# A change to a kernel

A Trainium2 kernel in raw Bass. Each change is traced through the code before it is run; then its result is given, and at the end why.

## The inputs

From the reference program:

~~~python
kernel_name = 'mk_gnn_preln_d4_gnn_r32_3f9e62'
~~~

The reference program's inputs, by name, type and shape:

~~~text
x: float32 [3125, 64]
src: int32 [53125]
dst: int32 [53125]
edge_attr_32: float32 [53125, 32]
edge_attr_64: float32 [53125, 64]
edge_weight: float32 [53125]
edge_weight_n2: float32 [53125]
L0_gnn_u: float32 [16, 1]
L0_gnn_W1: float32 [97, 128]
L0_gnn_b1: float32 [128]
L0_gnn_W2: float32 [128, 64]
L0_gnn_b2: float32 [64]
L1_gnn_W: float32 [64, 512]
L1_gnn_att_src: float32 [8, 64]
L1_gnn_att_dst: float32 [8, 64]
L1_gnn_bias: float32 [64]
L2_gnn_W1_msg: float32 [192, 64]
L2_gnn_b1_msg: float32 [64]
L2_gnn_W2_msg: float32 [64, 64]
L2_gnn_b2_msg: float32 [64]
L2_gnn_W1_upd: float32 [128, 64]
L2_gnn_b1_upd: float32 [64]
L2_gnn_W2_upd: float32 [64, 64]
L2_gnn_b2_upd: float32 [64]
L3_gnn_W: float32 [64, 64]
L3_gnn_b: float32 [64]
L3_gnn_deg_coeff: float32 [2]
L3_gnn_coeff_param: float32 [3]
L3_gnn_scale_param: float32 [1]
~~~

## The kernel

This version passes the check below. Parts that the changes do not touch are left out, as marked.

~~~python
import concourse.bass as bass
from concourse import mybir
# ... lines 3 to 8 stand in the diff
AX = mybir.AxisListType
P = 128
N = 3125
E = 53125
NT = 25
NP = NT * P
M = N + E
J = 440
L = P * J
SORT_W = 512
SORT_L = P * SORT_W
CP = L // SORT_W
TB = 44
NBLK = J // TB
RING = 2
BIG = 3.4028235e38
KEY_ONE = 1 << 28
D = 64
H = 8
WIN = 16
NWIN = 196
ACC_W = 200
IB = 12
BODIES = 54
ITEMS = IB * BODIES
IBW = 16
# ... lines 35 to 40 stand in the diff
FLAT = TB + 1
SETTLE = 10
EARLY = TB // 2
LEFT = 6
ROUNDS = NBLK // RING
# ... lines 46 to 50 left out
LAST = ((0, 24), (24, 12), (36, 8))
# ... lines 52 to 54 left out
PAIRS = [(2 * i, min(2, NT - 2 * i)) for i in range((NT + 1) // 2)]
def pairs_of(group):
    w, n = group
    return (n + 1) // 2, D * min(n, 2)
def pair_cols(t, w, n, k):
    return t[:, w + 2 * k:w + min(2 * k + 2, n), :].rearrange("p w d -> p (w d)")
# ... lines 61 to 66 stand in the diff
    def __init__(self, name, sb, dram):
        self.name = name
        self.keep = sb("keep" + name, [P, J])
        self.after = sb("after" + name, [P, J])
# ... lines 71 to 76 left out
        self.key = dram("key" + name, (SORT_L,), I32)
# ... lines 78 to 80 left out
def build(nc, a, out):
    top = ExitStack()
    with top:
        K = Kern()
        K.nc, K.a, K.out = nc, a, out
        K.semaphores, K.gathers = [], []
        def sb(n, s, d=F32):
            return top.enter_context(nc.sbuf_tensor(n, s, d))
        def dram(n, s, d=F32):
            return nc.dram_tensor(n, s, d, kind="Internal").ap()
        K.ident = sb("ident", [P, P])
        K.x = sb("x", [P, NT, D])
        K.hn = sb("hn", [P, NT, D])
        K.by_src = Order("s", sb, dram)
        K.by_dst = Order("d", sb, dram)
        K.meta = sb("meta", [P, J, 2], I32)
        K.st = sb("st", [P, D])
        K.nodes = sb("nodes", [P, J])
        K.keepc = sb("keepc", [CP, SORT_W])
        K.nxc = sb("nxc", [CP, 1])
        K.nmc = sb("nmc", [CP, 2])
        K.node0c = sb("node0c", [CP, 1], I32)
        K.nodec = sb("nodec", [CP, SORT_W])
        K.base = sb("base", [P, J])
        K.co = sb("co", [P, 5])
        K.co_parts = sb("co_parts", [P, 8])
        K.item_out = sb("item_out", [1, BODIES, IBW], I32)
        K.body_w = sb("body_w", [1, BODIES], I32)
        K.item_slot = sb("item_slot", [1, BODIES, IBW], I32)
        K.item_first = sb("item_first", [1, BODIES], I32)
        K.srct = sb("srct", [P, J], I32)
        K.cid = sb("cid", [P, SORT_W], I32)
        K.pcol = sb("pcol", [P, 1], I32)
        K.iot = sb("iot", [P, NP])
        K.sums0 = dram("sums0", (L, D))
        K.sums2 = dram("sums2", (L, D))
        K.sums3 = dram("sums3", (L, D))
        K.rowsd = dram("rowsd", (P, J, RE), I32)
        K.recp = dram("recp", (L, RE), I32)
        K.pairs = dram("pairs", (SORT_L,), I32)
        K.share = dram("share", (NP,))
        K.tab1 = dram("tab1", (NP, R1))
        K.tab2 = dram("tab2", (2 * NP, R2))
# ... lines 124 to 129 stand in the diff
                K.first = FirstList(first)
                sort_sources(K)
                layer0_pass(K)
            layer0_finish(K)
            with nc.sbuf_tensor("F", [P, H, SORT_W], F32) as K.F, \
                    nc.sbuf_tensor("item_rel", [P, ITEMS], F32) as K.item_rel, \
                    nc.sbuf_tensor("sel", [P, 4, ITEMS], F32) as K.sel:
                with nc.sbuf_tensor("atp", [P, J, 2 * H], F32) as K.atp, Phase(K, "l1g") as rows:
                    K.l1 = SourceRows(rows)
# ... lines 139 to 141 left out
                with nc.sbuf_tensor("acc", [P, ACC_W, D + 1], F32) as K.acc, Phase(K, "l1t") as tail:
# ... lines 143 to 147 left out
            with nc.sbuf_tensor("wh", [P, NT, R3], F32) as K.wh:
                with Phase(K, "l2o") as ph:
# ... lines 150 to 152 left out
                with Phase(K, "l3o") as ph:
                    T = Layer3Tail(ph)
                    layer3_gather(K, T)
# ... lines 156 to 162 stand in the diff
        if after != n + 1:
            sp.sem_clear(range(first, n + 1))
# ... lines 165 to 171 stand in the diff
    def __enter__(self):
        return self
    def __exit__(self, kind, *rest):
        if kind is None and self.meet:
# ... lines 176 to 192 left out
class Phase:
    def __init__(self, K, name):
        self.K, self.nc, self.name, self.st = K, K.nc, name, ExitStack()
# ... lines 196 to 200 left out
    def sb(self, n, s, d=F32):
        return self.st.enter_context(self.nc.sbuf_tensor(f"{self.name}_{n}", s, d))
    def ps(self, n, s=(P, 512), d=F32):
        return self.st.enter_context(self.nc.psum_tensor(f"{self.name}_{n}", list(s), d))
    def sem(self, n):
        s = self.nc.alloc_semaphore(name=f"{self.name}_{n}")
        self.K.semaphores.append(s)
        return s
    def gather_sem(self, n):
        return self.K.gathers.pop(0) if self.K.gathers else (self.sem(n), 0)
    def sems(self, *names):
        return [self.sem(n) for n in names]
class FirstList:
    def __init__(self, ph):
# ... lines 215 to 217 left out
        self.ranked, self.loaded, ph.K.by_src.indexed = ph.sems("ranked", "loaded", "indexed")
def sort_sources(K):
    nc = K.nc
    W = SORT_W
    with Phase(K, "sorts") as ph:
        raw = ph.sb("raw", [P, W], I32)
        X = [ph.sb("x0", [P, W]), ph.sb("x1", [P, W])]
# ... lines 225 to 230 left out
        loaded, step, turned, copied, done_, stored = ph.sems("loaded", "step", "turned", "copied", "done", "stored")
# ... lines 232 to 237 left out
        with Step(nc, pool_ahead=True) as block:
            @block.gpsimd
            def _(pool):
# ... lines 241 to 246 left out
                nc.gpsimd.affine_select(out=K.ident[:, :], in_=K.ident[:, :], compare_op=ALU.not_equal, fill=1.0,
                                        base=0, pattern=[[-1, P]], channel_multiplier=1).then_inc(framed, 1)
# ... lines 249 to 269 left out
            def _(pe):
                for i in range(AHEAD):
                    edges.project(nc, pe, i)
                pe.wait_ge(framed, 1)
                for m in range(len(turns)):
                    turn_blocks(nc, pe, turns[m], banks, K.ident[:, :], step, turned)
                    for i in units_after(m):
                        edges.project(nc, pe, i)
# ... lines 278 to 334 left out
def sort_network(v, dve, X, banks, side, sgn, flip, neg, step, copied, turns):
# ... lines 336 to 338 left out
    ready = None
# ... lines 340 to 388 left out
    m, c, ready, d = turn
# ... lines 390 to 396 left out
    m, c, ready, d = turn
# ... lines 398 to 401 left out
def sort_destinations(K):
    nc = K.nc
    W = SORT_W
    with Phase(K, "sortd") as ph:
        raw = ph.sb("raw", [P, W], I32)
        node = ph.sb("node", [P, 2, W], I32)
        other = ph.sb("other", [P, 2, W], I32)
        X = [ph.sb("x0", [P, 2 * W]), ph.sb("x1", [P, 2 * W])]
# ... lines 410 to 415 left out
        loaded, step, turned, copied, done_, stored = ph.sems("loaded", "step", "turned", "copied", "done", "stored")
        turns = []
        with Step(nc, pool_ahead=True) as block:
# ... lines 419 to 434 left out
            def _(pe):
                for m in range(len(turns)):
                    turn_blocks(nc, pe, turns[m], banks, K.ident[:, :], step, turned)
            @block.scalar
            def _(act):
                for m in range(len(turns)):
                    keep_partners(nc, act, turns[m], banks, side, turned, copied)
            @block.sync
            def _(sp):
                sp.dma_start(raw[:, :], K.a["nodesd"].rearrange("(p f) -> p f", p=P)).then_inc(loaded, 16)
                sp.dma_start(other[:, 0, :], K.a["srcs"].rearrange("(p f) -> p f", p=P)).then_inc(loaded, 16)
                sp.dma_start(other[:, 1, :], K.a["edge_bits"].rearrange("(p f) -> p f", p=P)).then_inc(loaded, 16)
                sp.wait_ge(done_, 1)
                sp.dma_start(K.pairs.rearrange("(p f) -> p f", p=P), node[:, 0, :]).then_inc(stored, 16)
                sp.dma_start(K.by_dst.key.rearrange("(p f) -> p f", p=P), node[:, 1, :]).then_inc(stored, 16)
                sp.wait_ge(stored, 32)
# ... lines 451 to 458 left out
        self.stored = [ph.sem(f"edges_stored{s}") for s in range(STAGES)]
        self.blank, self.laid, self.listed, self.projected, self.kept, self.done = ph.sems(
            "edge_blank", "laid", "listed", "projected", "kept", "edges_done")
# ... lines 462 to 476 left out
        for (first, _), landed in zip(LOADS, self.fetched):
# ... lines 478 to 514 left out
def list_setup(K, by):
    nc = K.nc
    with Phase(K, "set" + by.name) as ph:
# ... lines 518 to 527 left out
        node = ph.sb("node", [P, J])
# ... lines 529 to 531 left out
        turned = ph.sb("turned", [P, J + 1])
# ... lines 533 to 542 left out
        rows = [ph.ps(f"rows{i}", (P, 3 * 512)).rearrange("p (w j) -> p w j", j=512) for i in range(2)]
        after_p = ph.ps("after_p")
        keyed, loaded, hot, fetched, counted, begun, shifted, stored, blank = ph.sems(
# ... lines 546 to 551 left out
        keep, after, node0, fk, nm = by.keep, by.after, by.node0, by.fk, by.nm
        with Step(nc, pool_ahead=True) as block:
# ... lines 554 to 566 left out
            def _(dve):
# ... lines 568 to 635 left out
                for w, n in groups:
# ... lines 637 to 639 left out
                    v.scalar_tensor_tensor(held[:, ws], K.iot[:, ws], f[:, 0:1], past[:, ws], ALU.is_gt, ALU.subtract).then_inc(hot, 1)
# ... lines 641 to 658 left out
            def _(pe):
                for t, (w, n) in enumerate(groups):
                    pe.wait_ge(hot, t + 1)
                    if t >= 2:
                        pe.wait_ge(counted, t - 1)
                    for i in range(n):
                        last = nc.tensor.matmul(rows[t % 2][:, i, 0:J + 1], held[:, (w + i) * P:(w + i + 1) * P], turned[:, :],
                                                start=True, stop=True)
                    last.then_inc(fetched, 1)
# ... lines 668 to 670 left out
def rounds(engine, body, n=None):
    body(0, True)
    with engine.Fori(1, n or NBLK // RING) as it:
        body(it, False)
class Ring:
    def __init__(self, ph, width, dt=F32, size=RING, rows=True):
        self.size = size
        self.rows = ph.sb("rows", [P, size, TB, width], dt) if rows else None
        gathered = [ph.gather_sem(f"gathered{s}") for s in range(size)]
        self.gathered = [sem for sem, base in gathered]
        self.base = [base for sem, base in gathered]
# ... lines 682 to 693 stand in the diff
            nc.gpsimd.indirect_dma_start(
                out=ring.rows[:, s, j, :], out_offset=None, in_=table,
                in_offset=bass.IndirectOffsetOnAxis(ap=index(b, s, j), axis=axis)
            ).then_inc(landed, 16)
def pieces(ring, last):
    whole = [(b, 0, TB, ring.gathered[b % RING], ring.base[b % RING] + (b // RING + 1) * TB * 16) for b in range(NBLK - 1)]
    return whole + [(NBLK - 1, c, n, sem, base + n * 16) for (c, n), (sem, base) in zip(LAST, last)]
def seg_masks(v, keep, js, kb, mb=None, nb=None, mk=None):
    v.tensor_copy(kb[:, :], keep[:, js])
# ... lines 703 to 712 left out
def layer0_pass(K):
    nc = K.nc
    half = D // 2
    with Phase(K, "l0g") as ph:
        rows = ph.sb("rows", [P, J, R0], I32)
        K.bound = ph.sb("bound", [P, J])
        gathered = [ph.sem(f"gathered{b}") for b in range(NBLK)]
        K.gathers, K.recent = [(k, TB * 16) for k in gathered], list(gathered)
        begun = ph.sem("begun")
        list_setup(K, K.by_src)
        with Step(nc, pool_ahead=True) as block:
            @block.gpsimd
            def _(pool):
                pool.wait_ge(K.edges.done, 1)
                pool.wait_ge(K.by_src.indexed, 1)
                pool.sem_inc(begun, 1)
                for j in range(J):
                    nc.gpsimd.indirect_dma_start(
                        out=rows[:, j, :], out_offset=None, in_=K.a["rec_s"],
                        in_offset=bass.IndirectOffsetOnAxis(ap=K.by_src.ent[:, j:j + 1], axis=0)
                    ).then_inc(gathered[j // TB], 16)
# ... lines 734 to 744 left out
def layer0_sums(K, rows, gathered):
    nc = K.nc
    half = D // 2
    with Phase(K, "l0s") as ph:
# ... lines 749 to 752 left out
        sums = ph.sb("sums", [P, TB, D])
        blank, filled, scanned, packed = ph.sems("blank", "filled", "scanned", "packed")
        stored = ph.sem("stored")
        out = K.sums0.rearrange("(p j) d -> p j d", p=P)
        with Step(nc, pool_ahead=True) as block:
            @block.sync
            def _(sp):
                for b in range(NBLK):
                    sp.wait_ge(packed, b + 1)
                    sp.dma_start(out[:, b * TB:(b + 1) * TB, :], sums[:, :, :]).then_inc(stored, 16)
                K.edges.wait_stored(sp)
                sp.wait_ge(stored, NBLK * 16)
            @block.scalar
            def _(act):
                def fill(b):
                    s, js = b % RING, slice(b * TB, (b + 1) * TB)
# ... lines 769 to 815 left out
def collect(K, by, table, nsum, res, pool_ahead=False):
    nc = K.nc
    with Phase(K, "col" + table.tensor.name) as ph:
# ... lines 819 to 830 left out
        ready, begun, made, pm, got = ph.sems("ready", "begun", "made", "pm", "got")
        K.recent = K.recent + [got]
        nm, fk, end = by.nm, by.fk, by.end
        with Step(nc, pool_ahead) as block:
            @block.gpsimd
            def _(pool):
                pool.wait_ge(ready, 1)
                pool.sem_inc(begun, 1)
                for w in range(NT):
                    nc.gpsimd.indirect_dma_start(out=res[:, w, :], out_offset=None, in_=table,
                                                 in_offset=bass.IndirectOffsetOnAxis(ap=end[:, w:w + 1], axis=0)).then_inc(got, 16)
            @block.tensor
            def _(pe):
# ... lines 844 to 849 left out
                for w in range(NT):
                    last = nc.tensor.matmul(bp[w // 7][:, w % 7 * (D + 1):(w % 7 + 1) * (D + 1)], sel[:, w * P:(w + 1) * P], car[:, :],
# ... lines 852 to 901 left out
def node_dense(K, name, feat, F, w1, hid, func, b1, w2, put, w1d=None, pool_ahead=False, send=None, after=None):
# ... lines 903 to 905 left out
    with Phase(K, name) as ph:
# ... lines 907 to 912 left out
        turned, moved, second, used = ph.sems("turned", "moved", "second", "used")
        two = w2 is not None
        if two:
            first, acted = ph.sems("first", "acted")
        if two or w1 is not None:
            loaded = ph.sem("loaded")
        nl = (w1 is not None) + 2 * two
        C = D if two else hid
# ... lines 921 to 990 left out
            def _(dve):
                for t, (w, n) in enumerate(groups):
                    dve.wait_ge(second, t + 1)
                    put(nc.vector, slice(w, w + n), pc[t % 2][:, 0:n * C].rearrange("p (w c) -> p w c", c=C)).then_inc(used, 1)
                    if after is not None:
                        nc.vector.drain()
                        after(nc.vector, slice(w, w + n), n)
class Normalise:
    def __init__(self, K, ph):
        self.K = K
# ... lines 1001 to 1033 left out
            def _(act):
                act.wait_ge(self.spread, 1)
                nc.scalar.sqrt(var[:, :], var[:, :]).then_inc(self.rooted, 1)
def layer0_finish(K):
# ... lines 1038 to 1044 left out
        loaded = ph.sem("loaded")
# ... lines 1046 to 1051 left out
            def _(sp):
                sp.dma_start(b2[:, :], K.a["L0_gnn_b2"].unsqueeze(0).to_broadcast([P, D])).then_inc(loaded, 16)
                sp.dma_start(u0[:, :], K.a["L0_gnn_u"][0:1, :].to_broadcast([P, 1])).then_inc(loaded, 16)
# ... lines 1055 to 1080 left out
    with Phase(K, "t1") as ph:
        W = ph.sb("W", [D, H, D])
# ... lines 1083 to 1085 left out
        tab = ph.sb("tab", [P, NT, R1])
        loaded = ph.sem("loaded")
        with Step(nc, True) as block:
            @block.sync
            def _(sp):
                sp.dma_start(W[:, :, :], K.a["L1_gnn_W"].rearrange("k (h c) -> k h c", h=H)).then_inc(loaded, 16)
                for i, n in enumerate(("L1_gnn_att_src", "L1_gnn_att_dst")):
                    sp.dma_start(at[:, i], K.a[n].unsqueeze(0).to_broadcast([D, H, D])).then_inc(loaded, 16)
# ... lines 1094 to 1114 left out
            def _(sp):
                sp.wait_ge(past, 1)
                renew_semaphores(K, sp)
                sp.wait_ge(tabled, 16 * NG)
                sp.sem_inc(renewed, 1)
class EdgeRows:
    def __init__(self, ph):
        had = len(ph.K.semaphores)
        self.ring = Ring(ph, RE, I32)
        self.ordered = ph.sem("ordered")
        self.stored = [ph.sem(f"stored{s}") for s in range(RING)]
        self.past, self.tabled, self.renewed = ph.sems("past", "tabled", "renewed")
        self.sems = ph.K.semaphores[had:]
def store_edges(K, nc, pool, cols, s, count):
    pool.wait_ge(K.rows.ring.gathered[s], count)
    nc.gpsimd.dma_start(K.rowsd[:, cols, :], K.rows.ring.rows[:, s]).then_inc(K.rows.stored[s], 16)
def early_edges(K, first, n):
    nc = K.nc
    ring = K.rows.ring
    with Step(nc, meet=False) as block:
        @block.gpsimd
        def _(pool):
            if first == RING * TB:
                pool.wait_ge(K.rows.ordered, 1)
                K.edges.wait_stored(pool)
                pool.sem_inc(ring.begun, 1)
            else:
                pool.sem_inc(K.rows.past, 1)
            for c in range(first, first + n):
# ... lines 1144 to 1147 left out
                ).then_inc(ring.gathered[s], 16)
def remaining_edges(K):
    nc = K.nc
    ring, stored = K.rows.ring, K.rows.stored
    with Step(nc, meet=False) as block:
        @block.gpsimd
        def _(pool):
            def gather(b, it, s, between):
                pool.wait_ge(stored[s], (it - 1) * 16)
                pool.sem_inc(ring.begun, 1)
                for j in range(TB):
# ... lines 1159 to 1163 left out
                    ).then_inc(ring.gathered[s], 16)
            def store(it, s):
                store_edges(K, nc, pool, slice((it * RING + s) * TB, (it * RING + s + 1) * TB), s, it * TB * 16)
            for c in range(2 * RING * TB - LEFT, 2 * RING * TB):
                nc.gpsimd.indirect_dma_start(
                    out=ring.rows[:, 1, c % TB, :], out_offset=None, in_=K.recp,
                    in_offset=bass.IndirectOffsetOnAxis(ap=K.by_dst.ent[:, c:c + 1], axis=0)
                ).then_inc(ring.gathered[1], 16)
            for it in range(2, ROUNDS):
                gather(it * RING, it, 0, (it - 1, 1))
                gather(it * RING + 1, it, 1, (it, 0))
            gather(0, ROUNDS, 0, (ROUNDS - 1, 1))
            gather(1, ROUNDS, 1, None)
def src_to_tiles(K):
    nc = K.nc
    with Phase(K, "s2t") as ph:
        keyc = ph.sb("keyc", [CP, SORT_W], I32)
# ... lines 1181 to 1196 stand in the diff
                dve.wait_ge(loaded, 32)
                v.tensor_scalar(nodei[:, :], keyc[:, :], 13, None, ALU.logical_shift_right)
                v.tensor_scalar(srci[:, :], keyc[:, :], 0xFFF, None, ALU.bitwise_and)
                v.tensor_scalar(nxt[:, :], nxt[:, :], 12, 1, ALU.logical_shift_right, ALU.bitwise_and)
                v.drain()
                v.tensor_scalar(keyc[:, :], keyc[:, :], 12, 1, ALU.logical_shift_right, ALU.bitwise_and)
# ... lines 1203 to 1208 stand in the diff
                v.tensor_copy(K.node0c[:, :], nodei[:, 0:1])
                v.drain()
                v.tensor_tensor(K.nmc[:, 0:1], K.keepc[:, 0:1], same[:, :], ALU.mult)
                v.tensor_tensor(K.nmc[:, 1:2], K.nxc[:, :], same[:, :], ALU.mult)
                dve.wait_ge(turned, 1)
                v.tensor_copy(K.srct[:, :].rearrange("q (p g) -> q g p", g=4),
                              turn[:, :].rearrange("q (g p) -> q g p", g=4)[:, :, 0:CP])
            @block.tensor
            def _(pe):
                pe.wait_ge(ready, 1)
                for g in range(4):
                    last = nc.tensor.transpose(turn[:, g * P:g * P + CP], srcf[:, g * P:(g + 1) * P], K.ident[0:CP, 0:CP])
                last.then_inc(turned, 1)
class SourceRows:
    def __init__(self, ph):
# ... lines 1224 to 1232 stand in the diff
            pool.wait_ge(K.rows.renewed, 1)
            def ready(b, s, it):
                if it:
# ... lines 1236 to 1251 stand in the diff
        key = ph.sb("key", [P, J], I32)
        loaded = ph.sem("loaded")
        with Step(nc, True) as block:
            @block.sync
            def _(sp):
                sp.dma_start(key[:, :], K.by_dst.key[0:L].rearrange("(p j) -> p j", p=P)).then_inc(loaded, 16)
            @block.vector
            def _(dve):
                dve.wait_ge(loaded, 16)
                nc.vector.tensor_scalar(K.by_dst.ent[:, :], key[:, :], 0xFFFF, None, ALU.bitwise_and)
                nc.vector.drain().then_inc(K.rows.ordered, 1)
def layer1_softmax(K):
    nc = K.nc
    W = SORT_W
    with Phase(K, "l1s") as ph:
        A = ph.sb("A", [CP, 2 * H, W])
        F = K.F[0:CP]
        first = ph.sb("first", [P, R1])
# ... lines 1270 to 1274 left out
        last = ph.sb("last", [CP, H])
# ... lines 1276 to 1280 left out
        turned, taken, got, made, crossed, ready, expd, begin, begun = ph.sems(
            "turned", "taken", "got", "made", "crossed", "ready", "expd", "begin", "begun")
        with Step(nc, True) as block:
            @block.gpsimd
            def _(pool):
                pool.wait_ge(begin, 1)
                pool.sem_inc(begun, 1)
                nc.gpsimd.indirect_dma_start(out=first[0:CP, :], out_offset=None, in_=K.tab1,
                                             in_offset=bass.IndirectOffsetOnAxis(ap=K.node0c[:, 0:1], axis=0)).then_inc(got, 16)
            @block.tensor
            def _(pe):
                for s in range(RING):
                    pe.wait_ge(K.l1.kept[s], NBLK // RING)
                for r in range(2 * H):
# ... lines 1295 to 1298 left out
                    lt.then_inc(turned, 1)
                pe.wait_ge(made, 1)
                for i in range(2):
                    nc.tensor.matmul(small[0:H, i * P:i * P + CP], nmb[:, i, :], K.ident[0:CP, 0:CP], start=True, stop=True)
                nc.tensor.transpose(small[0:H, 2 * P:2 * P + CP], last[:, :], K.ident[0:CP, 0:CP]).then_inc(crossed, 1)
                pe.wait_ge(made, 2)
# ... lines 1305 to 1310 left out
            def _(act):
                for h in range(H):
                    act.wait_ge(ready, h + 1)
                    nc.scalar.activation(F[:, h, :], F[:, h, :], ACT.Exp).then_inc(expd, 1)
                for s in range(RING):
                    act.wait_ge(K.l1.stored[s], NBLK // RING * 16)
# ... lines 1317 to 1386 left out
def layer1_items(K):
    nc = K.nc
    HI = ITEMS // 2
    with Phase(K, "l1i") as ph:
# ... lines 1391 to 1398 left out
        first = ph.sb("first", [1, BODIES])
        slot = ph.sb("slot", [1, ITEMS])
        place = ph.sb("place", [1, ITEMS])
# ... lines 1402 to 1405 left out
        far, loaded, compared, counted, selected, spread = ph.sems(
            "far", "loaded", "compared", "counted", "selected", "spread")
        with Step(nc, act_ahead=True) as block:
            @block.sync
            def _(sp):
                st = K.by_dst.startd.rearrange("(w s) -> w s", s=WIN)
                sp.wait_ge(far, 1)
                with nc.allow_non_contiguous_dma(reason="one value per window"):
                    sp.dma_start(wst[:, 0:1], st[1:1 + P, 0:1]).then_inc(loaded, 16)
                    sp.dma_start(wst[0:NWIN - 1 - P, 1:2], st[1 + P:NWIN, 0:1]).then_inc(loaded, 16)
# ... lines 1416 to 1483 left out
def layer1_spread(K, T):
    nc = K.nc
    HI = ITEMS // 2
    with Phase(K, "l1x") as ph:
        bank = [ph.ps(f"bank{i}") for i in range(4)]
        spread, kept = ph.sems("spread", "kept")
        with Step(nc, True) as block:
            @block.sync
            def _(sp):
                sp.dma_start(T.bias[:, :], K.a["L1_gnn_bias"].unsqueeze(0).to_broadcast([P, D])).then_inc(T.biased, 16)
                sp.dma_start(T.W2[:, :].rearrange("k (i d) -> k i d", i=2),
                             K.a["L2_gnn_W1_msg"][D:3 * D, :].rearrange("(i k) d -> k i d", i=2)).then_inc(T.loaded, 16)
                sp.dma_start(T.b2[:, 0:D], K.a["L2_gnn_b1_msg"].unsqueeze(0).to_broadcast([P, D])).then_inc(T.loaded, 16)
                sp.wait_ge(T.blank, 1)
                for i in range(2):
                    sp.dma_start(T.W[i * D:(i + 1) * D, :, i * D:(i + 1) * D],
                                 K.a["L1_gnn_W"].rearrange("k (h c) -> k h c", h=H)).then_inc(T.loaded, 16)
# ... lines 1501 to 1512 left out
            def _(pe):
                for n in range(2 * H):
                    if n >= 4:
                        pe.wait_ge(kept, n - 3)
                    h, i = n // 2, n % 2
                    for g in range(4):
                        lt = nc.tensor.matmul(bank[n % 4][:, 0:HI], K.F[0:CP, h, g * P:(g + 1) * P],
                                              K.sel[0:CP, g, i * HI:(i + 1) * HI], start=(g == 0), stop=(g == 3))
                    lt.then_inc(spread, 1)
            @block.scalar
            def _(act):
                for n in range(2 * H):
                    h, i = n // 2, n % 2
                    act.wait_ge(spread, n + 1)
                    nc.scalar.copy(K.item_ex[:, h, i * HI:(i + 1) * HI], bank[n % 4][:, 0:HI]).then_inc(kept, 1)
def layer1_sums(K):
    nc = K.nc
    with Phase(K, "l1a") as ph:
        g = ph.sb("g", [P, 2, (IB + 1) * (D + 1)])
        place = ph.ps("place", (P, 512))[:, 0:2 * IB * WIN].rearrange("p (b i w) -> p b i w", b=2, i=IB)
        ranks = ph.ps("ranks", (P, 512))[:, 0:WIN]
        wt = ph.sb("wt", [P, 2, IB, H, WIN])
        zero = K.cid[0:1, :].bitcast(BF16)[:, 0:512]
        pa = [ph.ps(f"pa{b}", (P, IB * P)) for b in range(2)]
        used = [t[:, :].rearrange("p (w d) -> p w d", d=P)[:, :, 0:D + 1] for t in pa]
        fetched = [ph.sem(f"fetched{b}") for b in range(2)]
        weighed, multiplied, added, zeroed = ph.sems("weighed", "multiplied", "added", "zeroed")
        with Step(nc, True) as block:
            @block.sync
            def _(sp):
                sp.wait_ge(zeroed, 1)
                def body(it, first):
                    for b in range(2):
                        n = it * 2 + b
                        t, = values(nc, K.item_first[0:1, bass.ds(n, 1)], mybir.EngineType.SP, J - IB)
                        if not first:
                            sp.wait_ge(multiplied, n - 1)
                        sp.dma_start(g[:, b, 0:IB * (D + 1)], K.g1[:, bass.ds(t, IB), :].rearrange("p i d -> p (i d)")).then_inc(fetched[b], 16)
                rounds(sp, body, BODIES // 2)
            @block.tensor
            def _(pe):
                pe.wait_ge(zeroed, 1)
                def body(it, first):
# ... lines 1556 to 1573 left out
            def _(dve):
# ... lines 1575 to 1582 left out
                def add(n, b):
                    w, = values(nc, K.body_w[0:1, bass.ds(n, 1)], mybir.EngineType.DVE, ACC_W - IB)
                    dve.wait_ge(multiplied, n + 1)
                    sums = K.acc[:, bass.ds(w, IB), :]
# ... lines 1587 to 1603 left out
class Layer1Tail:
    def __init__(self, K, ph):
        self.W = ph.sb("W", [P, H, 2 * D])
        self.bias, self.b2, self.W2 = K.base[:, 0:D], K.base[:, D:D + R2], K.base[0:D, D + R2:D + 2 * R2]
        self.biased, self.loaded, self.blank = ph.sems("biased", "loaded", "blank")
SETS = ((0, 4), (4, 4), (8, 3), (11, 2))
NS = len(SETS)
TABS = 3
def layer1_tail(K, T):
# ... lines 1613 to 1620 left out
    with Phase(K, "l1f") as ph:
# ... lines 1622 to 1629 left out
        tab = ph.sb("tab", [P, TABS, 4, R2])
# ... lines 1631 to 1633 left out
        scaled, turned, moved, headed, kept, returned = ph.sems("scaled", "turned", "moved", "headed", "kept", "returned")
        added, spread, rooted, normed, turned2, moved2 = ph.sems("added", "spread", "rooted", "normed", "turned2", "moved2")
        second, tabled = ph.sems("second", "tabled")
        stored = [ph.sem(f"stored{i}") for i in range(TABS)]
        last = NT % 2 and len(PAIRS) - 1
        def wide_of(u):
            return D if u == last else P
        K.tab2_stored = [(stored[i], 32 * len(range(i, len(quads), TABS))) for i in range(TABS)]
        with Step(nc, pool_ahead=True) as block:
            @block.sync
            def _(sp):
                rows = lambda t: t.rearrange("(w p) r -> p w r", p=P)
                for q, (w, n) in enumerate(quads):
                    sp.wait_ge(tabled, q + 1)
                    i = q % TABS
                    sp.dma_start(rows(K.tab2[0:NP, 0:D])[:, w:w + n, :], tab[:, i, 0:n, 0:D]).then_inc(stored[i], 16)
# ... lines 1650 to 1655 stand in the diff
                for t in range(NS + 2):
                    if t < NS:
                        p0, n = SETS[t]
                        for u in range(p0, p0 + n):
                            w, k = PAIRS[u]
                            pe.wait_ge(scaled, u + 1)
                            for i in range(2):
# ... lines 1663 to 1667 left out
                                lt.then_inc(turned, 1)
                    if 1 <= t <= NS:
# ... lines 1670 to 1672 left out
                        if s >= 1:
                            pe.wait_ge(kept, s)
# ... lines 1675 to 1690 left out
                    if 1 <= t <= NS:
                        s = t - 1
                        pe.wait_ge(kept, s + 1)
# ... lines 1694 to 1798 left out
        loaded, d1, d2, a1, a2 = ph.sems("loaded", "d1", "d2", "a1", "a2")
        with Step(nc, meet=False) as block:
            @block.sync
            def _(sp):
                row = lambda n, k: K.a[n].unsqueeze(0).to_broadcast([P, k])
                sp.dma_start(co[:, 0:3], row("L3_gnn_coeff_param", 3)).then_inc(loaded, 16)
                sp.dma_start(co[:, 4:6], row("L3_gnn_deg_coeff", 2)).then_inc(loaded, 16)
                sp.dma_start(co[:, 6:7], row("L3_gnn_scale_param", 1)).then_inc(loaded, 16)
                sp.wait_ge(loaded, 48)
# ... lines 1808 to 1842 left out
            def _(act):
                act.wait_ge(d1, 1)
                nc.scalar.activation(z, z, ACT.Exp).then_inc(a1, 1)
                nc.scalar.activation(K.co[:, 4:5], K.co[:, 4:5], ACT.Exp).then_inc(a1, 1)
                nc.scalar.activation(co[:, 0:3], co[:, 0:3], ACT.Exp).then_inc(a1, 1)
                act.wait_ge(d2, 1)
                nc.scalar.activation(z, z, ACT.Ln).then_inc(a2, 1)
                nc.scalar.activation(K.co[:, 4:5], K.co[:, 4:5], ACT.Ln).then_inc(a2, 1)
class Layer2Tail:
    def __init__(self, K, ph):
        self.sums = ph.sb("sums", [P, TB, D])
# ... lines 1854 to 1856 left out
        self.own = flat_wh[:, 0:cols]
# ... lines 1858 to 1872 left out
        self.stored, self.shared, self.folded = ph.sems("stored", "shared", "folded")
# ... lines 1874 to 1880 left out
        loaded, turned, blank, laid, made, counted = ph.sems("loaded", "turned", "blank", "laid", "made", "counted")
        with Step(nc, meet=False) as block:
# ... lines 1883 to 1901 left out
            def _(pe):
                pe.wait_ge(loaded, 13 * 16)
                nc.tensor.transpose(turn[0:D, 0:D], W2m[:, :], K.ident[0:D, 0:D]).then_inc(turned, 1)
                pe.wait_ge(laid, 1)
                nc.tensor.matmul(prod[:, 0:D], wide[:, :], low[:, :], start=True, stop=True)
                nc.tensor.matmul(prod[0:2, D:2 * D], T.b2w[:, :], low[:, :], start=True, stop=True).then_inc(made, 1)
                pe.wait_ge(T.folded, 1)
# ... lines 1909 to 1944 left out
        ring = Ring(ph, R2)
# ... lines 1946 to 1948 left out
        turn, own = pair[:, 0:512], pair[:, 512:]
        at = ph.sb("at", [P, 2 * P])
        shared, turned, moved, projected = ph.sems("shared", "turned", "moved", "projected")
# ... lines 1952 to 1954 left out
        sums = T.sums
        first = ph.sb("first", [P, R2])
        q = ph.sb("q", [P, D])
        blank = ph.sem("blank")
        got, spread, mixed, acted, scanned, packed, kept, trailed = ph.sems(
            "got", "spread", "mixed", "acted", "scanned", "packed", "kept", "trailed")
        last = [ph.gather_sem(f"last{i}") for i in range(len(LAST))]
        stored = T.stored
        fetched, freed = ([ph.sem(f"{n}{s}") for s in range(RING)] for n in ("fetched", "freed"))
        out = K.sums2.rearrange("(p j) d -> p j d", p=P)
        parts = pieces(ring, last)
# ... lines 1966 to 1969 left out
        with Step(nc, pool_ahead=True) as block:
# ... lines 1971 to 2123 left out
        made, crossed, carry, kept, joined = ph.sems("made", "crossed", "carry", "kept", "joined")
        averaged, turned, moved, first, acted, second = ph.sems("averaged", "turned", "moved", "first", "acted", "second")
        spread, rooted, normed, turned3, moved3, third = ph.sems("spread", "rooted", "normed", "turned3", "moved3", "third")
        added, summed, tabled, stored = ph.sems("added", "summed", "tabled", "stored")
        K.tab3_stored = (stored, NG * 16)
# ... lines 2129 to 2131 left out
        with Step(nc, pool_ahead=True) as block:
            @block.gpsimd
            def _(pool):
                pool.wait_ge(T.stored, T.stores * 16)
                for w in range(NT):
                    nc.gpsimd.indirect_dma_start(out=res[:, w, :], out_offset=None, in_=K.sums2,
                                                 in_offset=bass.IndirectOffsetOnAxis(ap=by.end[:, w:w + 1], axis=0)).then_inc(got[w // 4], 16)
            @block.sync
            def _(sp):
                rows = lambda t: t.rearrange("(w p) r -> p w r", p=P)
                for g, (w, n) in enumerate(GROUPS):
                    sp.wait_ge(tabled, g + 1)
                    sp.dma_start(rows(K.tab3n[:, 0:R3])[:, w:w + n, :], wh[:, w:w + n, :]).then_inc(stored, 16)
                sp.wait_ge(*K.tab3_stored)
# ... lines 2146 to 2359 left out
        self.sums = ph.sb("sums", [P, TB, D])
        self.scale = ph.sb("scale", [P, NT])
        self.stored, = ph.sems("stored")
# ... lines 2363 to 2367 left out
        ring = Ring(ph, R3)
# ... lines 2369 to 2371 left out
        sums, stored = T.sums, T.stored
        first = ph.sb("first", [P, R3])
# ... lines 2374 to 2382 left out
        last = [ph.gather_sem(f"last{i}") for i in range(len(LAST))]
        freed = [ph.sem(f"freed{s}") for s in range(RING)]
        out = K.sums3.rearrange("(p j) d -> p j d", p=P)
        parts = pieces(ring, last)
# ... lines 2387 to 2390 left out
        with Step(nc, pool_ahead=True) as block:
            @block.gpsimd
            def _(pool):
                pool.wait_ge(*K.tab3_stored)
                nc.gpsimd.indirect_dma_start(out=first[:, :], out_offset=None, in_=K.tab3,
                                             in_offset=bass.IndirectOffsetOnAxis(ap=K.by_src.node0n[:, 0:1], axis=1)).then_inc(got, 16)
                def ready(b, s, it):
                    if it:
                        pool.wait_ge(freed[s], it)
                gather_blocks(nc, pool, ring, K.tab3, lambda b, s, j: K.by_src.other[:, b * TB + j:b * TB + j + 1], ready, last, axis=1)
            @block.sync
            def _(sp):
                for i, (b, c0, n, landed, count) in enumerate(parts):
                    sp.wait_ge(packed, i + 1)
                    sp.dma_start(out[:, b * TB + c0:b * TB + c0 + n, :], sums[:, c0:c0 + n, :]).then_inc(stored, 16)
# ... lines 2406 to 2502 left out
        made, crossed, carry, done, stored = ph.sems("made", "crossed", "carry", "done", "stored")
        with Step(nc) as block:
            @block.gpsimd
            def _(pool):
                pool.wait_ge(T.stored, T.stores * 16)
                for w in range(NT):
                    nc.gpsimd.indirect_dma_start(out=res[:, w, :], out_offset=None, in_=K.sums3,
                                                 in_offset=bass.IndirectOffsetOnAxis(ap=by.end[:, w:w + 1], axis=0)).then_inc(got[w // 4], 16)
# ... lines 2511 to 2557 left out
            def _(sp):
                for t, (w, n) in enumerate(GROUPS):
                    sp.wait_ge(done, t + 1)
                    if w + n < NT:
                        sp.dma_start(K.out[w * P:(w + n) * P, :].rearrange("(w p) d -> p w d", p=P), K.x[:, w:w + n, :]).then_inc(stored, 16)
                    else:
                        sp.dma_start(K.out[w * P:N, :], K.x[0:N - w * P, w, :]).then_inc(stored, 16)
                sp.wait_ge(stored, NG * 16)
# ... lines 2566 to 2582 left out
        body = np.concatenate([c.view(i32).reshape(E, -1) for c in columns] + [other.reshape(E, 1)], axis=1)
# ... lines 2584 to 2599 left out
~~~

## The check

Each version is built for the chip and then run in the instruction-level simulator with its race detector on. The run must end, and the outputs must be finite and agree with the reference within bounds. A version can fail by a data race, a semaphore race, a deadlock, NaN or inf, wrong values, a read of memory that it has not written, or a refusal by the build. The simulator fills memory that was never written with NaN and refuses most reads of bytes that still belong to an earlier tile.

## Change 1, to the kernel above

~~~diff
--- before.py
+++ after.py
@@ -3,6 +3,7 @@
 from contextlib import ExitStack
 F32 = mybir.dt.float32
 BF16 = mybir.dt.bfloat16
+F16 = mybir.dt.float16
 I32 = mybir.dt.int32
 ALU = mybir.AluOpType
 ACT = mybir.ActivationFunctionType
@@ -35,6 +36,8 @@
 R0 = 36
 RE = 66
 R1 = 82
+C2 = D + 17
+SPLITS = 3
 R2 = 128
 R3 = 2 * (D + 1)
 R3N = 3 * (D + 1)
@@ -61,6 +64,14 @@
 SIDE = NBLK
 CARRY_AT = (2, 4)
 NORMED = 3
+HOT_COLS = 6
+HOT_SLOTS = 6
+MIDDLE = NT * P // 2
+BLOCK_HOT = [HOT_COLS] + [2 * HOT_COLS] * (NBLK - 1)
+HOT_SETS = [(b, TB - n + c) for b, n in enumerate(BLOCK_HOT) for c in range(0, n, HOT_COLS)]
+HOT_AHEAD = 3
+def sets_through(b):
+    return sum(BLOCK_HOT[:b + 1]) // HOT_COLS
 class Kern:
     pass
 class Order:
@@ -124,6 +135,7 @@
         K.tab3 = dram("tab3", (NP * R3N // R3, R3))
         K.tab3n = K.tab3.rearrange("a b -> (a b)").rearrange("(n r) -> n r", r=R3N)
         K.g1 = dram("g1", (P, J, D + 1))
+        K.row1 = dram("row1", (L,), F16)
         with Phase(K, "ep") as ph:
             K.rows = EdgeRows(ph)
             with Phase(K, "first") as first:
@@ -156,7 +168,9 @@
                     layer3_tail(K, T)
 def renew_semaphores(K, sp):
     kept = {k.num for k in K.rows.sems + K.recent}
-    old = [k for k in K.semaphores if k.num not in kept]
+    retire(K, sp, [k for k in K.semaphores if k.num not in kept])
+    K.semaphores = K.rows.sems + K.recent
+def retire(K, sp, old):
     nums = sorted(k.num for k in old)
     first = nums[0]
     for n, after in zip(nums, nums[1:] + [-1]):
@@ -165,7 +179,6 @@
             first = after
     for k in old:
         K.nc.release_semaphore(k)
-    K.semaphores = K.rows.sems + K.recent
 class Step:
     def __init__(self, nc, pool_ahead=False, meet=True, act_ahead=False):
         self.nc, self.pool_ahead, self.meet, self.act_ahead = nc, pool_ahead, meet, act_ahead
@@ -682,12 +695,12 @@
         self.begun = ph.sem("begun")
 def block_cols(it, s, size=RING):
     return bass.ds((it * size + s) * TB, TB)
-def gather_blocks(nc, pool, ring, table, index, ready, last=None, axis=0):
+def gather_blocks(nc, pool, ring, table, index, ready, last=None, axis=0, hot=None):
     for b in range(NBLK):
         s, it = b % ring.size, b // ring.size
         ready(b, s, it)
         pool.sem_inc(ring.begun, 1)
-        for j in range(TB):
+        for j in range(TB - (hot[b] if hot else 0)):
             landed = ring.gathered[s]
             if last is not None and b == NBLK - 1:
                 landed = [sem for (c, n), (sem, base) in zip(LAST, last) if c <= j < c + n][0]
@@ -1181,16 +1194,20 @@
         nodei = ph.sb("nodei", [CP, SORT_W], I32)
         srci = ph.sb("srci", [CP, SORT_W], I32)
         srcf = ph.sb("srcf", [CP, SORT_W])
+        srch = ph.sb("srch", [CP, SORT_W], F16)
         nxt = ph.sb("nxt", [CP, 1], I32)
         same = ph.sb("same", [CP, 1])
         turn = ph.ps("turn")
-        loaded, ready, turned = ph.sems("loaded", "ready", "turned")
+        loaded, ready, turned, centred, listed = ph.sems("loaded", "ready", "turned", "centred", "listed")
         with Step(nc, True) as block:
             @block.sync
             def _(sp):
                 sp.dma_start(keyc[:, :], K.pairs[0:L].rearrange("(p j) -> p j", p=CP)).then_inc(loaded, 16)
                 with nc.allow_non_contiguous_dma(reason="one value per partition"):
                     sp.dma_start(nxt[:, :], K.pairs[SORT_W:SORT_W + L].rearrange("(p j) -> p j", p=CP)[:, 0:1]).then_inc(loaded, 16)
+                sp.wait_ge(centred, 1)
+                sp.dma_start(K.row1.rearrange("(p j) -> p j", p=CP), srch[:, :]).then_inc(listed, 16)
+                sp.wait_ge(listed, 16)
             @block.vector
             def _(dve):
                 v = nc.vector
@@ -1203,6 +1220,7 @@
                 v.tensor_copy(K.nodec[:, :], nodei[:, :])
                 v.tensor_copy(srcf[:, :], srci[:, :])
                 v.drain().then_inc(ready, 1)
+                v.tensor_scalar(srch[:, :], srcf[:, :], -float(MIDDLE), None, ALU.add).then_inc(centred, 1)
                 v.tensor_copy(K.keepc[:, :], keyc[:, :])
                 v.tensor_copy(K.nxc[:, :], nxt[:, :])
                 v.tensor_tensor(same[:, :], K.nodec[:, 0:1], K.nodec[:, SORT_W - 1:], ALU.is_equal)
@@ -1224,9 +1242,11 @@
         self.ring = Ring(ph, R1)
         self.kept = [ph.sem(f"kept{s}") for s in range(RING)]
         self.stored = [ph.sem(f"stored{s}") for s in range(RING)]
+        self.reloaded, self.placed = ph.sems("reloaded", "placed")
 def layer1_gather(K):
     nc = K.nc
     ring, kept, stored = K.l1.ring, K.l1.kept, K.l1.stored
+    tab = K.F[:, :, :].rearrange("p h w -> p (h w)")[:, 0:NT * R1].rearrange("p (t r) -> p t r", r=R1)
     with Step(nc, meet=False) as block:
         @block.gpsimd
         def _(pool):
@@ -1236,16 +1256,105 @@
                     pool.wait_ge(kept[s], it)
                     pool.wait_ge(stored[s], it * 16)
             store_edges(K, nc, pool, slice(RING * TB, (RING + 1) * TB), 0, TB * 16)
-            gather_blocks(nc, pool, ring, K.tab1, lambda b, s, j: K.srct[:, b * TB + j:b * TB + j + 1], ready)
+            gather_blocks(nc, pool, ring, K.tab1, lambda b, s, j: K.srct[:, b * TB + j:b * TB + j + 1], ready, hot=BLOCK_HOT)
+        @block.sync
+        def _(sp):
+            sp.dma_start(tab, K.tab1.rearrange("(w p) r -> p w r", p=P)).then_inc(K.l1.reloaded, 16)
         @block.scalar
         def _(act):
-            def body(it, first):
-                for s in range(RING):
-                    act.wait_ge(ring.gathered[s], ring.base[s] + (it + 1) * TB * 16)
-                    act.dma_start(K.g1[:, block_cols(it, s), :], ring.rows[:, s, :, 0:D + 1]).then_inc(stored[s], 16)
-                    nc.scalar.copy(K.atp[:, block_cols(it, s), :], ring.rows[:, s, :, D + 1:D + 17]).then_inc(kept[s], 1)
-            rounds(act, body)
+            for b in range(NBLK):
+                s, it = b % RING, b // RING
+                js = slice(b * TB, (b + 1) * TB)
+                act.wait_ge(K.l1.placed, sets_through(b))
+                act.wait_ge(ring.gathered[s], ring.base[s] + sum(TB - BLOCK_HOT[c] for c in range(s, b + 1, RING)) * 16)
+                act.dma_start(K.g1[:, js, :], ring.rows[:, s, :, 0:D + 1]).then_inc(stored[s], 16)
+                nc.scalar.copy(K.atp[:, js, :], ring.rows[:, s, :, D + 1:D + 17]).then_inc(kept[s], 1)
+    before = len(K.semaphores)
     layer1_items(K)
+    hot_rows(K, tab)
+    K.passed = K.semaphores[before:]
+def hot_rows(K, tab):
+    nc = K.nc
+    ring = K.l1.ring
+    width = HOT_COLS * P
+    with Phase(K, "l1h") as ph:
+        parts = ph.sb("parts", [P, NT, SPLITS, C2], BF16)
+        line = ph.sb("line", [P, HOT_AHEAD, width], F16)
+        hot = ph.sb("hot", [P, HOT_SLOTS, width], BF16)
+        node = ph.sb("node", [P, NT])
+        own = ph.sb("own", [P, 1])
+        zero = ph.sb("zero", [1, 512], BF16)
+        sums = [ph.ps(f"sums{i}", (P, HOT_COLS // 2 * 512))[:, :].rearrange("p (c w) -> p c w", w=512) for i in range(2)]
+        split, made, used, summed = ph.sems("split", "made", "used", "summed")
+        listed = [ph.sem(f"listed{i}") for i in range(HOT_AHEAD)]
+        def part(c):
+            return slice(c % 2 * SPLITS * C2, (c % 2 + 1) * SPLITS * C2)
+        with Step(nc, meet=False) as block:
+            @block.sync
+            def _(sp):
+                for k, (b, j) in enumerate(HOT_SETS):
+                    if k >= HOT_AHEAD:
+                        sp.wait_ge(made, (k - HOT_AHEAD + 1) * NT)
+                    first = (b * TB + j) * P
+                    sp.dma_start(line[:, k % HOT_AHEAD, :], K.row1[first:first + width].unsqueeze(0).to_broadcast([P, width])
+                                 ).then_inc(listed[k % HOT_AHEAD], 16)
+            @block.tensor
+            def _(pe):
+                pe.wait_ge(split, 1)
+                for k in range(len(HOT_SETS)):
+                    if k >= 2:
+                        pe.wait_ge(K.l1.placed, k - 1)
+                    for i in range(HOT_COLS // 2):
+                        nc.tensor.matmul(sums[k % 2][:, i, 0:2 * SPLITS * C2], zero[:, 0:P], zero[:, 0:2 * SPLITS * C2], start=True, stop=False)
+                    for t in range(NT):
+                        pe.wait_ge(made, k * NT + t + 1)
+                        for c in range(HOT_COLS):
+                            last = nc.tensor.matmul(sums[k % 2][:, c // 2, part(c)], hot[:, (k * NT + t) % HOT_SLOTS, c * P:(c + 1) * P],
+                                                    parts[:, t].rearrange("p s r -> p (s r)"), start=False, stop=t == NT - 1 and c % 2 == 1)
+                        last.then_inc(summed if t == NT - 1 else used, 1)
+            @block.vector
+            def _(dve):
+                v = nc.vector
+                def place(k):
+                    b, j = HOT_SETS[k]
+                    s, it = b % RING, b // RING
+                    dve.wait_ge(summed, k + 1)
+                    if it:
+                        dve.wait_ge(K.l1.kept[s], it)
+                        dve.wait_ge(K.l1.stored[s], it * 16)
+                    for i in range(HOT_COLS // 2):
+                        last = v.tensor_reduce(ring.rows[:, s, j + 2 * i:j + 2 * i + 2, 0:C2],
+                                               sums[k % 2][:, i, 0:2 * SPLITS * C2].rearrange("p (c s r) -> p c r s", c=2, s=SPLITS),
+                                               AX.X, ALU.add)
+                    last.then_inc(K.l1.placed, 1)
+                v.memset(zero[:, :], 0.0)
+                v.tensor_copy(own[:, :], K.pcol[:, :])
+                v.drain()
+                v.tensor_scalar(node[:, :], K.iot[:, 0:NP:P], own[:, 0:1], -float(MIDDLE), ALU.add, ALU.add)
+                dve.wait_ge(K.l1.reloaded, 16)
+                for i in range(SPLITS):
+                    v.tensor_copy(parts[:, :, i, :], tab[:, :, 0:C2])
+                    v.drain()
+                    if i < SPLITS - 1:
+                        v.tensor_tensor(tab[:, :, 0:C2], tab[:, :, 0:C2], parts[:, :, i, :], ALU.subtract)
+                        v.drain()
+                v.drain().then_inc(split, 1)
+                for k in range(len(HOT_SETS)):
+                    dve.wait_ge(listed[k % HOT_AHEAD], (k // HOT_AHEAD + 1) * 16)
+                    for t in range(NT):
+                        n = k * NT + t
+                        if n >= HOT_SLOTS:
+                            m = n - HOT_SLOTS
+                            if m % NT == NT - 1:
+                                dve.wait_ge(summed, m // NT + 1)
+                            else:
+                                dve.wait_ge(used, m - m // NT + 1)
+                        v.tensor_scalar(hot[:, n % HOT_SLOTS, :], line[:, k % HOT_AHEAD, :], node[:, t:t + 1], None, ALU.is_equal
+                                        ).then_inc(made, 1)
+                    if k:
+                        place(k - 1)
+                place(len(HOT_SETS) - 1)
+                v.drain()
 def edge_order(K):
     nc = K.nc
     with Phase(K, "eo") as ph:
@@ -1650,6 +1759,7 @@
                     sp.dma_start(rows(K.tab2[NP:, D:])[:, w:w + n, :], tab[:, i, 0:n, D:]).then_inc(stored[i], 16)
                 for sem, count in K.tab2_stored:
                     sp.wait_ge(sem, count)
+                retire(K, sp, K.passed)
             @block.tensor
             def _(pe):
                 pe.wait_ge(T.loaded, 64)
~~~

### Trace

1. Hunks, in order.
 - Constants: `F16`, `C2 = 81`, `SPLITS = 3`, `MIDDLE = 1600`, `BLOCK_HOT = [6] + [12]*9`, and 19 `HOT_SETS`: (0,38), then (b,32) and (b,38) for b = 1..9.
 - DRAM `row1` (L, F16).
 - `retire` split out of `renew_semaphores`.
 - `gather_blocks` gains `hot`, which shortens each block.
 - `src_to_tiles` writes `srch` and stores it to `row1`; semaphores `centred`, `listed`.
 - `SourceRows` gains `reloaded`, `placed`.
 - `layer1_gather` loads `tab` into `K.F`, and its ACT loop is unrolled with new counts.
 - `hot_rows` is new: six PSUM banks, one-hot matmuls on PE, and `place` on DVE.
 - `layer1_tail` retires `K.passed` on SP.

2. Does `row1` hold the order that `srct` has? `srct[q, 4p+g]` takes `srcf[p, g*128+q]`, whose position is p*512+g*128+q = (4p+g)*128+q. `first = (b * TB + j) * P` starts column b*44+j and runs 768 elements for six columns. The last set starts at (396+38)*128 = 55552 and ends at 56320 = L. The orders agree and the range is in bounds.

3. Is fp16 exact? Node numbers 0..3199 become -1600..1599, inside ±2048, so every integer is exact. `srcf` is drained before `ready`, so `srch` reads finished data. SP waits `centred`, stores, then waits `listed` 16 before that step's meet, so `row1` is landed before `hot_rows` loads `line`.

4. Node table: `node` = 128t + own - 1600, if `iot` counts along the row and `pcol` is the partition, as their use suggests; their fills are left out. `tab` is `tab1.rearrange("(w p) r -> p w r")`, so partition p, tile t is row 128t+p, matching. 25*82 = 2050 floats fit in `F`'s 4096. `tab1` was awaited by `sp.wait_ge(tabled, 16 * NG)` on the same SP earlier.

5. Split: bf16 copy, drain, subtract, drain, three times. Three parts of about eight bits keep nearly the full fp32 value; a one-hot product picks them and `tensor_reduce` sums them. Rows 3125..3199 are also multiplied, by 0 unless matched. A NaN there would spread, but their fill is left out and nothing printed makes them NaN.

6. PSUM legality. Per bank, 2*243 = 486 columns ≤ 512. The `zero` matmul with `start=True` clears the bank's bits and writes all 486 columns; later matmuls with `start=False` accumulate. The Trainium skill (PSUM) says `first_mm` clears bits over the whole bank, so a start per half would have been wrong; here only one opens each bank. Two `sums` of three banks give six of eight. All operands are bf16. `tensor_reduce` takes one PSUM input and writes fp32 to SBUF; its output [P,2,81] matches input [P,2,81,3].

7. Slots on `hot`. n = 6: m = 0, `used` ≥ 1. n = 30: m = 24, m%25 = 24, so `summed` ≥ 1. n = 31: m = 25, `used` ≥ 25, namely matmuls 0..23 and 25. n = 474, the last: m = 468, 468-18+1 = 451, which is 469 matmuls less 18 set ends. The counts hold.

8. `line` ring. k = 3 waits `made` ≥ 25, all comparisons of set 0. Each `listed[i]` has one DMA in flight, with DVE waiting (k//3+1)*16; k = 18 waits 112 on slot 0. That closes the mixing of two DMAs on one semaphore.

9. Sums double buffer. PE at k = 2 waits `placed` ≥ 1. DVE does place(0) after making set 1, before set 2, and place(0) needs `summed` ≥ 1 only. No cycle there.

10. Ring and ACT. b = 0: `placed` ≥ 1, gathered base + 38*16. b = 1: `placed` ≥ 3, 32*16. b = 2: 5, (38+32)*16. b = 9: 19, 160*16. place(3) for b = 2 waits `kept[0]` ≥ 1 and `stored[0]` ≥ 16, from ACT's block 0, which needs `placed` ≥ 1. Pool writes columns below 32 or 38 and DVE the rest, so bytes are disjoint. Ordered.

11. Does the meet of `layer1_items` stop this? It is `Step(nc, act_ahead=True)` between the gather and `hot_rows`. If Pool joined that meet, Pool would be stuck at block 2 on `kept[0]`, ACT on `placed`, and DVE at the meet: a deadlock. The exit code is left out. Softmax's Pool code opens with `pool.wait_ge(begin, 1)`, which would be of little use had Pool just met the others; that suggests ACT running ahead carries Pool with it. Undecided by printed lines, and the largest risk.

12. Leaving `hot_rows` without a meet: softmax reuses its SBUF and banks. PE first waits `K.l1.kept[s]` = 5 for both s, which follows `placed` 19, so all reductions out of `sums` are complete. DVE finished with `v.drain()`, and it had waited for every `summed`, hence for PE's reads of `hot` and `parts`. Pool's `first` waits `begin`. ACT touches `F` only after `ready`. `F` was altered in place as `tab`, and its last reader is DVE itself.

13. `retire(K, sp, K.passed)` runs on SP after the `tab2_stored` waits, several meets after the last use of those semaphores by PE, DVE and SP; neither printed set is used by Pool. Could a reused number be incremented by Pool, which runs ahead of the tail's meet, before SP's clear? Layer 2's Pool lines and the allocator's order are left out, and seven from `hot_rows` with at least six from items could be taken first by `Layer2Tail` and its setup, on meeting engines. Possible, not shown.

14. Space: `hot_rows` adds 12150 + 4608 + 9216 bytes, `zero` and small tiles; the total cannot be formed.

15. Weighing: the arithmetic, counts and lifetimes close. Ranked doubts are the meet of `layer1_items` (deadlock, met first), then the clear against Pool. The riskiest new access is DVE writing ring slots beside Pool's gathers, closed by `dve.wait_ge(K.l1.kept[s], it)` and `dve.wait_ge(K.l1.stored[s], it * 16)`. The forecast is a pass.

Verdict before the run: it passes the check (chance of passing: 66 in 100).

### Result

The version passed the check. It also gave the right result on a Trainium2 chip.

## Why change 1 passed

A near version failed with a data race:

~~~text
RaceCondition: Single-core race (core 0)
WRITE(l1s_mb) without proper synchronization with prior op READ(l1h_sums0) which is DVE instruction #1665, but this WRITE is only synchronized with DVE instructions through #1661.
Prior Instruction I-10466 : DVE TensorReduce wait:S[l1g_stored1]>=64 out=[dt.float32@l1g_rows_set+6724:[[7216, 128], [82, 2], [1, 81]]] in=[dt.float32@l1h_sums0_set:[[1536, 128], [243, 2], [1, 81], [81, 3]]] op=AluOpType.add axis=AxisListType.X 
[cut]
~~~

From that version to this one:

~~~diff
--- before.py
+++ after.py
@@ -1355,4 +1355,5 @@
                         place(k - 1)
                 place(len(HOT_SETS) - 1)
+                v.drain()
 def edge_order(K):
     nc = K.nc
~~~

The easiest place to break is the exit of `hot_rows`. It uses `Step(nc, meet=False)`, so no meet separates its last `place` from softmax, whose `l1s_mb` takes PSUM of `l1h_sums0`.

The near version lacks only the final `v.drain()`. Its message names DVE #1665, a TensorReduce. Output offset 6724 = 82*82 is ring slot 1, column 38, and `S[l1g_stored1]>=64` means it = 4. That is the first reduce of `place(len(HOT_SETS) - 1)`: set 18, even, hence `sums0`. The later write of `l1s_mb` was ordered only through #1661.

The rule comes from the message: a write that reuses these bytes must be ordered after the DVE read; if the writer is DVE too, program order alone did not count. The writer's engine is not printed. It is likely DVE, since `seg_masks(v, keep, js, kb, mb=None, ...)` names an `mb` operand, and a drain carrying no increment orders what DVE itself does next. With `v.drain()` the last reduces finish before DVE goes on, and the version passed in the simulator and gave the right result on chip. The near version on a chip: not run.

The Trainium skill (VectorE) warns that the automatic DRAIN does not make a same-engine read-after-write safe; this hazard is a write after a read.

The trace in hindsight. Step 12 decided it: it examined the exit without a meet and noted "DVE finished with `v.drain()`". It was incomplete, since it rested the banks' safety on PE's wait for `kept`; the reported write was ordered only through #1661, before the reduce #1665, so that wait did not order it. One detail is false: step 5 has the subtraction done three times, but `if i < SPLITS - 1` makes it two, after the first and second copies; its conclusion stands. Recounted: 19 sets; 451 `used`; 112 for k = 18; 160*16 for b = 9; 12150, 4608 and 9216 bytes.

The pass settles, for the simulator, step 11's deadlock doubt over the meet of `layer1_items` and step 13's clear against Pool. Both steps rested on left-out lines, step 11 with a guess from `pool.wait_ge(begin, 1)`. Step 5 left the fill of the padding rows open, and step 14 formed no space total.

To carry over. When a phase ends without a meet and the next phase reuses its PSUM, find the first writer of each reused bank on any engine, DVE included, and check that a drain or wait orders it after the last reduce that read the bank.
